# A change to a kernel

A Trainium2 kernel in raw Bass. Each change is traced through the code before it is run; then its result is given, and at the end why.

## The inputs

From the reference program:

~~~python
kernel_name = 'mk_adj_preln_d2_adj_r2_5f3689'
~~~

The reference program's inputs, by name, type and shape:

~~~text
x: float32 [4096, 128]
adj: float32 [4096, 4096]
L0_gnn_weight: float32 [128, 128]
L0_gnn_bias: float32 [128]
L1_gnn_context: float32 [4096, 256]
L1_gnn_W_common: float32 [128, 256]
L1_gnn_w_left: float32 [128]
L1_gnn_b_left: float32 []
L1_gnn_w_right: float32 [128]
L1_gnn_b_right: float32 []
~~~

## The kernel

This version passes the check below. Parts that the changes do not touch are left out, as marked.

~~~python
import math
from contextlib import ExitStack
import concourse.bass as bass
from concourse import mybir
F32 = mybir.dt.float32
F16 = mybir.dt.float16
BF16 = mybir.dt.bfloat16
I8 = mybir.dt.int8
I32 = mybir.dt.int32
F8 = mybir.dt.float8e4
ALU = mybir.AluOpType
ACT = mybir.ActivationFunctionType
AX_X = mybir.AxisListType.X
RMAX = bass.bass_isa.ReduceOp.max
P = 128
Q = 32
NQ = P // Q
L = 4
CH = L * P
XSLOTS = 4
W = L * NQ * 16
RH = L * NQ // 2
HB = 2
HALVES = L // HB
TSLOTS = 4
XT_AHEAD = 4
BESIDE = 8
HIGH_BY_ACT = 5
CLIPPED_BY_POOL = 2
LOW, HIGH = range(NQ // 2), range(NQ // 2, NQ)
MIN_NORM2 = 1e-30
MAX_NORM = 1.0 - 1e-5
ARTANH_RIM = 6.103033822758835
ARTANH_CLIP = 1.0 - 1e-7
LN_EPS = 1e-5
SLOPE = 0.2
SCALE = 4096.0
ONES = 2.0 ** -15 * (1.0 + 0x383838 / 2.0 ** 23)
EDGE_SCALE, EDGE_BIAS = -2.0 ** 60, 2.0 ** -80
class Steps:
    def __init__(self, eng, sem, base=0):
        self.eng, self.sem, self.base, self.n = eng, sem, base, 0
    def __call__(self, ins):
        self.n += 1
        ins.then_inc(self.sem, 1)
        self.eng.wait_ge(self.sem, self.base + self.n)
def bass_two_graph_layers(nc, x, adj, weight, bias, context, w_common, w_left, b_left, w_right, b_right, out):
    N, D = x.shape
    C = context.shape[1]
    NK = N // P
    NC = N // CH
    TH = NC * HALVES
    GW = 2 * D + 2
    assert D == P and NC % 2 == 0 and NC >= 4 and w_common.shape == (P, C)
    with ExitStack() as ctx:
        def sb(name, shape, dt):
            return ctx.enter_context(nc.sbuf_tensor(name, shape, dt))
        def sem(name):
            return ctx.enter_context(nc.semaphore(name))
        mask = sb("mask", [P, NC, NK, CH], I8)
        h2_room = sb("h2_room", [P, NK * D * 4], I8)
        XT_BYTES = NK * D * 4
        SLOTS = 4
# ... lines 64 to 66 left out
        room = sb("room", [P, max(phase_1_bytes, phase_2_bytes) + CH * 4], I8)
# ... lines 68 to 77 left out
        constants = sb("constants", [P, 5], F32)
        def view(tensor, offset, shape, dt):
            size = {F32: 4, F16: 2, I32: 4, I8: 1, F8: 1}[dt]
            n = 1
            for s in shape:
                n *= s
            v = tensor[:, offset:offset + n * size].bitcast(dt)
            if len(shape) == 2:
                v = v.rearrange("p (a b) -> p a b", a=shape[0])
            if len(shape) == 3:
                v = v.rearrange("p (a b c) -> p a b c", a=shape[0], b=shape[1])
            return v
        o = 0
        xt = view(room, o, [NK, D], F32)
        o += NK * D * 4
        loaded = view(room, o, [XSLOTS, RH, W], F32)
        o += XSLOTS * CH * L * 4
        turned = view(room, o, [TSLOTS, CH], F32)
        o = room.shape[1] - CH * 4
        support_T = view(room, o, [CH], F32)
        nl_at = XT_BYTES
        assert (NC - XSLOTS) % XSLOTS == 0
        nl_even = view(room, nl_at, [CH], F32)
        o = nl_at + CH * 4
        G = [None, None]
        for w in (0, 1):
            G[w] = view(room, o, [NK, GW], F16)
            o += NK * GW * 2
        slot_bytes = 2 * L * CH
        def halves_of(dt, shape):
            n = L * CH
            return ([view(room, at * slot_bytes + half * n, shape, dt) for at in range(SLOTS)] for half in (0, 1))
        signs_of, _ = halves_of(I8, [L, CH])
        neg_words, pos_words = halves_of(I32, [L * CH // 4])
        neg, pos = halves_of(F8, [L, CH])
# ... lines 113 to 120 left out
        y = view(h2_room, o, [L, D], F32)
        o += L * D * 4
        x1k = view(h2_room, o, [L, D], F32)
        nl = [nl_even, relu_u[:].rearrange("p l d -> p (l d)")]
        scratch = mask[:, :, :, :].rearrange("p c k i -> p (c k i)")
        place = [NC * NK * CH]
        def tmp(shape):
            n = 4
            for d in shape:
                n *= d
            place[0] -= n
            assert place[0] >= NK * CH
            return view(scratch, place[0], shape, F32)
        cx = tmp([NK, C])
        w_wide, Wc = tmp([2, P]), tmp([C])
        x_in, h, mx = tmp([NK, D]), tmp([NK, D]), tmp([NK, D + 1])
        W_in, WT, b_colv, hb_colv = tmp([D]), tmp([D + 1]), tmp([1]), tmp([1])
        bias_b, hb, b_sq = tmp([D]), tmp([D]), tmp([D])
        hT, fb = tmp([2, L * P]), tmp([XT_AHEAD, D])
        stats0, mv0 = tmp([NK, 6]), tmp([NK, 2])
        sv, table_cells = tmp([26, NK]), tmp([5])
        def products_in(t):
            return t.rearrange("p k d -> p (k d)")[:, 0:BESIDE * C].rearrange("p (k c) -> p k c", c=C)
        last_part = NK // BESIDE - 1
        first_products, products = products_in(x_in), products_in(cx[:, last_part * BESIDE:, :])
        spare_at = (NC - 2) * L * D * 4
        def late(shape):
            nonlocal spare_at
            at = spare_at
            spare_at += math.prod(shape) * 4
            assert spare_at <= NK * D * 4
            return view(h2_room, at, shape, F32)
        v_rows, lr, extreme, neg_l = late([2, C]), late([2, NK]), late([2]), late([NK])
        wlr, top_wide, neg_rows = late([4]), late([P]), late([NK])
        assert NK == Q
        ps = ctx.enter_context(nc.psum_tensor("ps", [P, 8, 512], F32))
        acc = [ps[:, 2 * n:2 * n + 2, 0:CH // 2] for n in (0, 1)]
        support, sq1, sq2 = (ps[:, n, :].rearrange("p (l d) -> p l d", l=L) for n in (5, 6, 7))
        ps_hT = [ps[:, 0, :], ps[:, 1, :]]
        ps_mx = [ps[:, n:n + 2, 0:2 * (D + 1)].rearrange("p n (a d) -> p n a d", a=2) for n in (2, 6)]
        ps_v, ps_W, ps_top = ps[:, 4, :], ps[:, 5, 0:P + 1], ps[:, 4, 0:P]
        nl_dram = nc.dram_tensor("neg_left", (NK, P), F32, kind="Internal").ap()
        weights_in, context_weights_in = sem("weights_in"), sem("context_weights_in")
        x_in_sem, cx_in = [sem(f"x_loaded_{s}") for s in range(NC)], [sem(f"context_loaded_{l}") for l in range(L)]
        zeroed, ident_made, powers_made = sem("ident_zeroed"), sem("ident_made"), sem("powers_made")
        adj_in = [sem(f"adj_loaded_{s}") for s in range(XSLOTS)]
        block_turned, block_multiplied, half_signed = sem("block_turned"), sem("block_multiplied"), sem("half_signed")
        dve_step, pool_step, weight_heads, weights_summed = (sem("dve_step"), sem("pool_step"), sem("weight_heads"),
                                                            sem("weights_summed"))
        bias_summed, bias_powers, bias_tanh, bias_ready = (sem("bias_summed"), sem("bias_powers"), sem("bias_tanh"),
                                                           sem("bias_ready"))
        small_turned, wt_copied, w_widened = sem("small_turned"), sem("wt_copied"), sem("w_widened")
# ... lines 173 to 176 left out
        roots_asked, roots_done = sem("roots_asked"), sem("roots_done")
        act_asked, act_done = sem("act_asked"), sem("act_done")
        tangent_scales, fb_ready, xt_ready = sem("tangent_scales"), sem("fb_ready"), sem("xt_ready")
# ... lines 180 to 192 left out
        nl_loaded = [sem("nl_loaded_even"), sem("nl_loaded_odd")]
# ... lines 194 to 202 left out
        def nodes(t):
            return t.rearrange("(l b s q) d -> s b q l d", b=NQ, l=L, q=Q)
        x_n, out_n = nodes(x), nodes(out)
        cx_l = context.rearrange("(l b s q) d -> l b q s d", b=NQ, l=L, q=Q)
        adj_n = adj.rearrange("(h r s q) (l b j) -> s l h b q r j", h=2, r=RH, q=Q, b=NQ, j=W)
        def load_tile(eng, c, tile, quarters):
            for b in quarters:
                eng.dma_start(loaded[b * Q:(b + 1) * Q, tile % XSLOTS],
                              adj_n[c, *run_and_half(c, tile), b]).then_inc(adj_in[tile % XSLOTS], 16)
        def run_and_half(c, tile):
            return (tile // 2, tile % 2) if isinstance(c, int) and c == 0 else (tile % L, tile // L)
        def blocks_of(c, unit):
            first = unit % L * 2 * L + run_and_half(c, unit // L)[0]
            return first, first + L
        tangent_order = [k for unit in range(NK) if unit // L % 2 == 0 for k in blocks_of(0, unit)]
        def pick(view_, c):
            if isinstance(c, int):
                return view_[c]
            v = view_[bass.ds(c, 1)]
            names = "abdefg"[:len(v.shape) - 1]
            return v.rearrange(f"z {' '.join(names)} -> (z {names[0]}) {' '.join(names[1:])}")
        def chunked(eng, chunk):
            chunk(0, 0)
            chunk(1, 1)
            with eng.Fori(1, NC // 2) as pair:
                chunk(pair * 2, 0)
                chunk(pair * 2 + 1, 1)
        def cols(t, start, n):
            return t[:, start:start + n] if isinstance(start, int) else t[:, bass.ds(start, n)]
        def nl_count(c, parity):
            if isinstance(c, int):
                return 16 * (c // 2 + 1)
            return c * 8 + (8 if parity else 16)
        def slot(c, g):
            return g % SLOTS
        def slot_free(eng, c, g):
            if g >= SLOTS:
                eng.wait_ge(parts_used, c * (NC - 1) + g - SLOTS + 1)
            elif not (isinstance(c, int) and c == 0):
                if g == SLOTS - 1:
                    eng.wait_ge(rows_summed, c * L)
                else:
                    eng.wait_ge(parts_used, c * (NC - 1) - (NC - 1) + g + SLOTS + 1)
        def compared_by_dve(c, g):
            return L if isinstance(c, int) and c == 0 and g == 0 else HB
        def by_l(t, l, j=None):
            v = t.rearrange("p (s l) d -> p l s d", l=L)[:, l]
            return v if j is None else v[:, j * L:(j + 1) * L]
        def four(g):
            return slice(g * L, (g + 1) * L)
        block = ctx.enter_context(nc.Block())
        @block.sync
        def _(sp):
            def load_x_in(g, blocks):
                for b in blocks:
                    sp.dma_start(x_in[b * Q:(b + 1) * Q, four(g)], x_n[g, b]).then_inc(x_in_sem[g], 16)
            for g in range(NC):
                load_x_in(g, LOW if g < HIGH_BY_ACT else range(NQ))
            for g in range(NC):
                sp.wait_ge(x_in_sem[g], 16 * NQ)
            def load_context():
                for l in range(L):
                    for b in range(NQ):
                        sp.dma_start(by_l(cx, l)[b * Q:(b + 1) * Q], cx_l[l, b]).then_inc(cx_in[l], 16)
            def load(c):
                for g in range(NC):
                    first_tiles = c == 0 and g < XSLOTS
                    if not first_tiles:
                        sp.wait_ge(block_turned, c * NK + L * (g - XSLOTS + 1))
                    load_tile(sp, c, g, (0, 2, 1, 3) if first_tiles else LOW)
                    if c == 0 and g == XSLOTS - 1:
                        load_context()
            def neg_left_row(c, parity):
                sp.dma_start(nl[parity], (nl_dram[c * L:(c + 1) * L] if isinstance(c, int) else
                                          nl_dram[bass.ds(c * L, L)]).rearrange("(a l) p -> a (l p)", a=1)
                             .broadcast_to([P, CH])).then_inc(nl_loaded[parity], 16)
            for c in range(NC):
                load(c)
            sp.wait_ge(nl_stored, 16 * NQ)
            sp.wait_ge(block_turned, NC * NK - (XSLOTS - 1) * L)
            neg_left_row(0, 0)
            def rows_out(p):
                os = pick(out_n, p)
                for b in range(NQ):
                    sp.dma_start(x1k[b * Q:(b + 1) * Q], os[b]).then_inc(x1_loaded, 16)
                sp.wait_ge(y_ready, p + 1)
                for b in range(NQ):
                    sp.dma_start(os[b], y[b * Q:(b + 1) * Q]).then_inc(out_stored, 16)
            def chunk_of_phase_2(c, parity):
                sp.wait_ge(parts_ready, c * NC - NC)
                neg_left_row(c, parity)
                rows_out(c - 2)
            sp.wait_ge(x1_ready, NC)
            neg_left_row(1, 1)
            sp.wait_ge(x1_stored, NC * 16 * NQ)
            sp.wait_ge(rest_ready, NK)
            sp.wait_ge(rest0_ready, NC)
            with sp.Fori(1, NC // 2) as pair:
                chunk_of_phase_2(pair * 2, 0)
                chunk_of_phase_2(pair * 2 + 1, 1)
            rows_out(NC - 2)
            for b in range(NQ):
                sp.dma_start(x1k[b * Q:(b + 1) * Q], out_n[NC - 1, b]).then_inc(x1_loaded, 16)
            for l in range(0, L, 2):
                sp.wait_ge(y_ready, NC + l // 2)
                for b in range(NQ):
                    sp.dma_start(out_n[NC - 1, b][:, l:l + 2], y[b * Q:(b + 1) * Q, l:l + 2]).then_inc(out_stored, 16)
            sp.wait_ge(out_stored, (NC + 1) * 16 * NQ)
        @block.gpsimd
        def _(pool):
# ... lines 313 to 327 left out
            def power(dst, src, exponent):
                n = src.shape[1]
                return nc.gpsimd.tensor_tensor(dst, src, exponent.broadcast_to([P, n]), ALU.pow)
            def square_h(g):
                pool.wait_ge(h_ready, g + 1)
                pool.wait_ge(clipped, g + 1)
                nc.gpsimd.tensor_tensor(x_in[:, four(g), :], h[:, four(g), :], h[:, four(g), :], ALU.mult).then_inc(
                    h_squared, 1)
            for g in range(NC):
# ... lines 337 to 350 left out
            def product_of(w, part):
                ks = slice(part * BESIDE, (part + 1) * BESIDE)
                room_of = first_products if part == last_part else products
                side(tt(room_of, cx[:, ks, :], v_rows[:, w, :].unsqueeze(1).broadcast_to([P, BESIDE, C]), ALU.mult))
            def sum_of(w, part):
                ks = slice(part * BESIDE, (part + 1) * BESIDE)
                room_of = first_products if part == last_part else products
                n = C // 2
                while n:
                    dst = room_of[:, :, 0:n] if n > 1 else lr[:, w, ks].unsqueeze(2)
                    side(tt(dst, room_of[:, :, 0:n], room_of[:, :, n:2 * n], ALU.add))
                    n //= 2
            def sums_and_rows():
                tt(r_col[:], lr[:, 1, :], wlr[:, 3:4].broadcast_to([P, NK]), ALU.add).then_inc(r_ready, 1)
                side(tt(lr[:, 0, :], lr[:, 0, :], wlr[:, 2:3].broadcast_to([P, NK]), ALU.add))
                tt(neg_l, constants[:, 2:3].broadcast_to([P, NK]), lr[:, 0, :], ALU.subtract).then_inc(neg_ready, 1)
            def store_rows():
                pool.wait_ge(neg_turned, 1)
                for b in range(NQ):
                    pool.dma_start(nl_dram[:, b * Q:(b + 1) * Q], neg_rows[b * Q:(b + 1) * Q]).then_inc(nl_stored, 16)
            def widen_largest():
                pool.wait_ge(top_ready, 1)
                nc.gpsimd.tensor_copy(top_wide, extreme[:, 0:1].broadcast_to([P, P])).then_inc(top_widened, 1)
            def exponents():
                pool.wait_ge(top_ready, 2)
                R = extreme[:, 1:2].broadcast_to([P, NK])
                side(tt(a_col, lr[:, 0, :], R, ALU.add))
                side(tt(s1_col, r_col[:], R, ALU.subtract))
                side(tt(b_col, a_col, constants[:, 0:1].broadcast_to([P, NK]), ALU.mult))
                side(tt(s0_col, s1_col, constants[:, 0:1].broadcast_to([P, NK]), ALU.mult))
                nc.gpsimd.tensor_scalar(lr[:, 0, :], a_col, 0.0, None, ALU.max)
                side(nc.gpsimd.tensor_scalar(neg_l, a_col, 0.0, SLOPE, ALU.min, ALU.mult))
                side(tt(lr[:, 0, :], lr[:, 0, :], neg_l, ALU.add))
                tt(a_col, a_col, lr[:, 0, :], ALU.subtract).then_inc(exponents_ready, 1)
                tt(b_col, b_col, lr[:, 0, :], ALU.subtract).then_inc(exponents_ready, 1)
            def scaled_weights():
                pool.wait_ge(exponentials_done, 1)
                two = factors[:, 2:4, :].rearrange("p a k -> p (a k)")
                tt(two, two, constants[:, 1:2].broadcast_to([P, 2 * NK]), ALU.mult).then_inc(factors_ready, 1)
            part_order = [last_part] + list(range(last_part))
            turns = [(w, part) for part in part_order for w in range(2)]
            def beside(n):
                w, part = turns[n // 2] if n < 2 * len(turns) else (None, None)
                if part is not None:
                    product_of(w, part) if n % 2 == 0 else sum_of(w, part)
                elif n == 2 * len(turns):
                    sums_and_rows()
                elif n == 2 * len(turns) + 1:
                    store_rows()
                elif n == 2 * len(turns) + 2:
                    widen_largest()
                elif n == 2 * len(turns) + 3:
                    exponents()
            def shrink(p):
                UI, RN, F, VN = (post[:, a:a + L] for a in (8, 12, 20, 24))
                pool.wait_ge(sums_ready, p + 1)
                chain = Steps(pool, post_step, p * POOL_POST)
                chain(nc.gpsimd.tensor_scalar(post[:, 0:8], post[:, 0:8], MIN_NORM2, None, ALU.max))
                chain(tt(post[:, 8:16], post[:, 0:8], powers[:], ALU.pow))
                chain(nc.gpsimd.tensor_scalar(F, UI, ARTANH_RIM, 1.0, ALU.mult, ALU.min))
                tt(VN, F, RN, ALU.mult).then_inc(shrunk_ready, 1)
                chain(tt(post[:, 16:20], post[:, 4:8], powers[:, 0:L], ALU.pow))
            def residual(p):
                INV, TH_, TF, CO = (post[:, a:a + L] for a in (16, 28, 32, 56))
                pool.wait_ge(tanh_ready, p + 1)
                chain = Steps(pool, post_step, p * POOL_POST + 4)
                chain(nc.gpsimd.tensor_scalar(TF, TH_, MAX_NORM, None, ALU.min))
                chain(tt(CO, TF, INV, ALU.mult))
                chain(tt(relu_u[:], relu_u[:], CO.unsqueeze(2).broadcast_to([P, L, D]), ALU.mult))
                pool.wait_ge(xk_loaded, p * (16 * NQ) + 16 * NQ)
                tt(xk[:], relu_u[:], xk[:], ALU.add).then_inc(x1_ready, 1)
            def affine(p):
                pool.wait_ge(var_ready, p + 1)
                chain = Steps(pool, post_step, p * POOL_POST + 7)
                nc.gpsimd.tensor_scalar(post[:, 44:48], mv[:, :, 0], -1.0, None, ALU.mult)
                chain(nc.gpsimd.tensor_scalar(post[:, 40:44], mv[:, :, 1], LN_EPS, None, ALU.add))
                chain(tt(post[:, 48:52], post[:, 40:44], powers[:, 0:L], ALU.pow))
                tt(post[:, 36:40], post[:, 44:48], post[:, 48:52], ALU.mult).then_inc(norm2_ready, 1)
            POOL_POST = 9
            def store_x1(p):
                pool.wait_ge(x1_ready, p + 1)
                for b in range(NQ):
                    pool.dma_start(out_n[p, b], xk[b * Q:(b + 1) * Q]).then_inc(x1_stored, 16)
            def load_x(p):
                if p:
                    pool.wait_ge(x1_stored, p * (16 * NQ))
                    pool.wait_ge(h2_ready, p)
                for b in range(NQ):
                    pool.dma_start(xk[b * Q:(b + 1) * Q], x_n[p, b]).then_inc(xk_loaded, 16)
            load_x(0)
            pool.wait_ge(v_copied, 1)
            for l in range(L):
                pool.wait_ge(cx_in[l], 16 * NQ)
            pool.wait_ge(xt_ready, NK)
            beside(0)
            beside(1)
            for p in range(NC - 1):
                shrink(p)
                beside(3 * p + 2)
                if p == NC - 2:
                    scaled_weights()
                residual(p)
                store_x1(p)
                beside(3 * p + 3)
                affine(p)
                beside(3 * p + 4)
                load_x(p + 1)
            pool.wait_ge(weight_cols, 1)
            for g in range(NC):
                ks, place_of = (slice(n * L, n * L + L) for n in (g, (g - 1) % NC))
                scaled, head, rest = h2[:, place_of, :], G[0][:, ks, 0:D], G[0][:, ks, D:2 * D]
                pool.wait_ge(h2_ready, g + 1)
# ... lines 463 to 477 left out
            def last_steps(c, parity):
                step = Steps(pool, pool_step, c)
                pool.wait_ge(recip_ready, c + 1)
                if not (isinstance(c, int) and c == 0):
                    pool.wait_ge(out_stored, c * (16 * NQ))
                step(nc.gpsimd.tensor_tensor(y, summed[:, :, 0:D], summed[:, :, D:2 * D], ALU.add))
                ins = nc.gpsimd.tensor_tensor(y, y, post[:, 52:52 + L].unsqueeze(2).broadcast_to([P, L, D]), ALU.mult)
                ins.then_inc(summed_read, 1)
                pool.wait_ge(y_relu, c + 1)
                pool.wait_ge(x1_loaded, c * (16 * NQ) + 16 * NQ)
                nc.gpsimd.tensor_tensor(y, y, x1k, ALU.add).then_inc(y_ready, 1)
            last_steps(0, 0)
# ... lines 490 to 495 left out
        def _(pe):
            pe.wait_ge(ident_made, 1)
            pe.wait_ge(weights_in, 16 * 3)
            def turn_h(g):
                pe.wait_ge(h_ready, g + 1)
                pe.wait_ge(clipped, g + 1)
                if g >= 2:
                    pe.wait_ge(hT_copied, g - 1)
                for n in range(L):
                    mm = pe.transpose(ps_hT[g % 2][:, n * P:(n + 1) * P], h[:, g * L + n, :], ident[:])
                mm.then_inc(hT_turned, 1)
            def times_W(g):
                pe.wait_ge(hT_copied, g + 1)
                if g == 0:
                    pe.wait_ge(wt_copied, 1)
                if g >= 2:
                    pe.wait_ge(mx_copied, g - 1)
                    pe.wait_ge(mx_squared, g - 1)
                for n in range(L):
                    mm = pe.matmul(ps_mx[g % 2][:, n // 2, n % 2, :], hT[:, g % 2, n * P:(n + 1) * P], WT, start=True,
                                   stop=True)
                mm.then_inc(mx_done, 1)
# ... lines 518 to 529 left out
            def turn_support(p):
                pe.wait_ge(support_copied, p + 1)
                if not (isinstance(p, int) and p == 0):
                    pe.wait_ge(relu_ready, p)
                    pe.wait_ge(u_squared, p)
                for l in range(L):
                    mm = pe.transpose(support[:, l, :], support_T[:, l * P:(l + 1) * P], ident[:])
                mm.then_inc(support_turned, 1)
            def product(c, parity):
# ... lines 539 to 541 left out
                for k in range(NK):
                    pe.wait_ge(block_turned, c * NK + k + 1)
                    if number and c == 0:
                        pe.wait_ge(xt_ready, tangent_order.index(blocks_of(c, k)[1]) + 1)
                    l, h = run_and_half(c, k // L)
                    for j in range(2):
                        mm = pe.matmul(acc[parity][:, h], xt[:, tangent_order.index(blocks_of(c, k)[j]), :],
                                       turned[:, k % TSLOTS, j * (CH // 2):(j + 1) * (CH // 2)],
                                       start=(l == 0 and k % L == 0 and j == 0),
                                       stop=(l == L - 1 and k % L == L - 1 and j == 1))
                    mm.then_inc(block_multiplied, 1)
                    if k == 2 and not (number and c == 0):
                        turn_support(c - 1)
                    if k == 0 and c == NC - 1:
                        pe.wait_ge(top_widened, 1)
                        pe.matmul(ps_top, top_wide, ident[:], start=True, stop=True).then_inc(top_spread, 1)
            for c_ in range(NC):
                product(c_, c_ % 2)
            turn_support(NC - 1)
            def attend(c, parity):
# ... lines 562 to 587 left out
        def _(act):
# ... lines 589 to 591 left out
            for g in range(HIGH_BY_ACT):
                for b in HIGH:
                    act.dma_start(x_in[b * Q:(b + 1) * Q, four(g)], x_n[g, b]).then_inc(x_in_sem[g], 16)
            def copy_hT(g):
                act.wait_ge(hT_turned, g + 1)
                if g >= 2:
                    act.wait_ge(mx_done, g - 1)
                nc.scalar.activation(hT[:, g % 2, :], ps_hT[g % 2], ACT.Copy).then_inc(hT_copied, 1)
            def copy_mx(g):
                act.wait_ge(mx_done, g + 1)
                nc.scalar.activation(mx[:, four(g), :].rearrange("p (n a) d -> p n a d", a=2), ps_mx[g % 2],
                                     ACT.Copy).then_inc(mx_copied, 1)
                act.wait_ge(h_squared, g + 1)
                nc.scalar.activation(h[:, four(g), :].rearrange("p (n a) d -> p n a d", a=2), ps_mx[g % 2][:, :, :, 0:D],
                                     ACT.Square).then_inc(mx_squared, 1)
# ... lines 607 to 617 left out
            for n, (asked, count, fn, row, rows, done) in enumerate((
# ... lines 619 to 621 left out
                nc.scalar.activation(table_cells[:, n:n + 1], powers[:, L:L + 1], fn)
                act.wait_ge(asked, count)
                nc.scalar.activation(sv[:, row:row + rows, :], sv[:, row:row + rows, :], fn).then_inc(done, 1)
                if n == 0:
                    act.wait_ge(v_made, 1)
                    nc.scalar.activation(v_rows.rearrange("p a b -> p (a b)"), ps_v, ACT.Copy).then_inc(v_copied, 1)
            def bias_part(n):
                if n >= XT_AHEAD:
                    act.wait_ge(xt_ready, n - XT_AHEAD + 1)
                k = tangent_order[n]
                nc.scalar.activation(fb[:, n % XT_AHEAD, :], hb, ACT.Copy, scale=sv[:, 14, k:k + 1]).then_inc(
                    fb_ready, 1)
            act.wait_ge(tangent_scales, 1)
            for n in range(XT_AHEAD):
                bias_part(n)
            def post_steps(p):
                row = p * L
                def copy():
                    act.wait_ge(block_multiplied, p * NK + NK)
                    if not (isinstance(p, int) and p == 0):
                        act.wait_ge(support_turned, p)
                    nc.scalar.activation(support_T[:].rearrange("p (h n) -> p h n", h=2), acc_of[0],
                                         ACT.Copy).then_inc(support_copied, 1)
                def squares():
                    act.wait_ge(relu_ready, p + 1)
                    nc.scalar.activation(sq1, support, ACT.Square).then_inc(u_squared, 1)
                    nc.scalar.activation(sq2, relu_u[:], ACT.Square).then_inc(relu_squared, 1)
                def tanh():
                    act.wait_ge(shrunk_ready, p + 1)
                    nc.scalar.activation(post[:, 28:32], post[:, 24:28], ACT.Tanh).then_inc(tanh_ready, 1)
                def normed():
                    act.wait_ge(norm2_ready, p + 1)
                    if isinstance(p, int) and p == NC - 1:
                        act.wait_ge(rest0_ready, 1)
                    for l in range(L):
                        dst = (h2[:, row + l, :] if isinstance(p, int) else
                               h2[:, bass.ds(row + l, 1), :].rearrange("p o d -> p (o d)"))
                        ins = nc.scalar.activation(dst, xk[:, l, :], ACT.Relu, bias=post[:, 36 + l:37 + l],
                                                   scale=post[:, 48 + l:49 + l])
                    ins.then_inc(h2_ready, 1)
                return copy, squares, tanh, normed
            acc_of = [None]
            def signs(c, parity):
                number = isinstance(c, int)
                acc_of[0] = acc[1 - parity]
                steps = {}
                if c >= 1:
                    copy, squares, tanh, _ = post_steps(c - 1)
                    steps = {0: copy, 4: squares, 9: tanh}
                if c >= 2:
                    steps[2] = post_steps(c - 2)[3]
                if c == NC - 1:
                    steps[7] = exponentials
                mc = mask[:, c].rearrange("p (s l) (h i) -> p l h s i", l=L, h=2)
                for half in range(TH):
                    act.wait_ge(block_turned, c * NK + HB * (half + 1))
                    slots = half % HALVES * HB
                    (l, h), s = run_and_half(c, half // HALVES), half % HALVES * L
                    nc.scalar.activation(mc[:, l, h, s:s + L],
# ... lines 681 to 683 left out
                    if number and c == 0:
                        for n in range(XT_AHEAD + half * HB, min(NK, XT_AHEAD + (half + 1) * HB)):
                            bias_part(n)
                    if half in steps:
                        steps[half]()
                    if half % HALVES == HALVES - 1:
                        tile = half // HALVES + XSLOTS
                        if tile < NC:
                            load_tile(act, c, tile, HIGH)
                        elif c < NC - 1:
                            load_tile(act, c + 1, tile - NC, HIGH)
            def exponentials():
                act.wait_ge(exponents_ready, 2)
                every = factors[:].rearrange("p a k -> p (a k)")
                nc.scalar.activation(every, every, ACT.Exp).then_inc(exponentials_done, 1)
            for c in range(NC):
                signs(c, c % 2)
# ... lines 701 to 705 left out
            def heads(g):
                act.wait_ge(h2_ready, g + 1)
                for k in range(g * L, g * L + L):
                    nc.scalar.activation(G[1][:, k, 0:D], h2[:, k, :], ACT.Copy,
                                         scale=s1_col[:, k:k + 1]).then_inc(head_ready, 1)
# ... lines 711 to 734 left out
            def relu_rows(p):
                act.wait_ge(summed_read, p + 1)
                nc.scalar.activation(y, y, ACT.Relu).then_inc(y_relu, 1)
            def scale_rows(p):
                for t in range(L):
                    act.wait_ge(rows_summed, p * L + t + 1)
                    if not (isinstance(p, int) and p == 0 and t < 2):
                        act.wait_ge(rows_taken, p * L + t - 1)
                    nc.scalar.activation(neg_part[:, t % 2, :], ps[:, 2 * t, 0:GW], ACT.Copy,
                                         scale=cols(b_col, p * L + t, 1)).then_inc(neg_scaled, 1)
# ... lines 745 to 747 left out
        def _(dve):
# ... lines 749 to 751 left out
            def stats_of_x(g):
                dve.wait_ge(x_in_sem[g], 16 * NQ)
                for k in range(g * L, (g + 1) * L):
                    ins = v.bn_stats(stats0[:, k, :], x_in[:, k, :])
                ins.then_inc(spread0_ready, 1)
            def means_of_x(g):
                dve.wait_ge(spread0_ready, g + 1)
                for k in range(g * L, (g + 1) * L):
                    ins = v.bn_aggr(mv0[:, k, :], stats0[:, k, :])
                ins.then_inc(mean0_ready, 1)
            def bias_squares():
                dve.wait_ge(weights_in, 16 * 3)
                step(v.tensor_tensor(b_sq, bias_b, bias_b, ALU.mult))
                step(v.reduce_sum(post[:, 0:1], b_sq, AX_X))
                v.tensor_scalar(post[:, 0:1], post[:, 0:1], MIN_NORM2, None, ALU.max).then_inc(bias_summed, 1)
            def bias_column():
                dve.wait_ge(bias_tanh, 1)
                step(v.scalar_tensor_tensor(out=post[:, 4:5], in0=post[:, 2:3], scalar=MAX_NORM, in1=post[:, 3:4],
                                            op0=ALU.min, op1=ALU.mult))
                v.tensor_scalar(hb_colv, b_colv, post[:, 4:5], None, ALU.mult).then_inc(bias_ready, 1)
            def bias_rows():
                step(v.tensor_scalar(hb, bias_b, post[:, 4:5], None, ALU.mult))
                step(v.tensor_tensor(b_sq, hb, hb, ALU.mult))
                v.reduce_sum(b2, b_sq, AX_X)
            def inverse_variances():
                dve.wait_ge(mean0_ready, NC)
                step(v.tensor_scalar(sv[:, 0, :], mv0[:, :, 1], LN_EPS, None, ALU.add))
                v.reciprocal(sv[:, 2, :], sv[:, 0, :])
            def turn_block(c, k):
                g, l = k // L, k % L
                if l == 0:
                    dve.wait_ge(adj_in[g % XSLOTS], c * (16 * NQ * NC // XSLOTS) + 16 * NQ * (g // XSLOTS + 1))
                if not (isinstance(c, int) and c == 0 and k < TSLOTS):
                    dve.wait_ge(block_multiplied, c * NK + k - TSLOTS + 1)
                    if k % HB == 0:
                        dve.wait_ge(half_signed, c * TH + (k - TSLOTS) // HB + 1)
                v.transpose(
                    turned[:, k % TSLOTS, :].rearrange("p (j r i) -> p j r i", j=2, r=RH),
                    loaded[:, g % XSLOTS, :, 2 * l * Q:2 * (l + 1) * Q].rearrange("p r (j q) -> p j r q", j=2)).then_inc(
                    block_turned, 1)
            def norms_of_h(g):
                dve.wait_ge(h_squared, g + 1)
                v.reduce_sum(sv[:, 7, four(g)], x_in[:, four(g), :], AX_X)
            def norms_of_mx(g):
                dve.wait_ge(mx_squared, g + 1)
                return v.reduce_sum(sv[:, 6, four(g)], h[:, four(g), :], AX_X)
            def clip(g):
                dve.wait_ge(mean0_ready, g + 1)
                for k in range(g * L + CLIPPED_BY_POOL, (g + 1) * L):
                    ins = v.tensor_scalar(h[:, k, :], x_in[:, k, :], mv0[:, k, 0:1], 0.0, ALU.subtract, ALU.max)
                ins.then_inc(clipped, 1)
# ... lines 803 to 827 left out
            MB = mx[:, :, D]
# ... lines 829 to 846 left out
            step(v.tensor_tensor(HN, sv[:, 7, :], sv[:, 2, :], ALU.mult))
            v.tensor_scalar(sv[:, 5:8, :], sv[:, 5:8, :], MIN_NORM2, None, ALU.max).then_inc(roots_asked, 1)
            turn_block(0, 0)
            dve.wait_ge(roots_done, 1)
# ... lines 851 to 858 left out
            XY = sv[:, 16, :]
            step(v.tensor_tensor(XY, P1, MB, ALU.mult))
            step(v.tensor_scalar(XY, XY, 2.0, 1.0, ALU.mult, ALU.add))
            A, B, DEN = sv[:, 17, :], sv[:, 18, :], sv[:, 19, :]
# ... lines 863 to 876 left out
            step(v.scalar_tensor_tensor(out=HN, in0=T2, scalar=b2, in1=T1, op0=ALU.mult, op1=ALU.add))
            v.tensor_scalar(HN, HN, MIN_NORM2, None, ALU.max).then_inc(roots_asked, 1)
            turn_block(0, 2)
            dve.wait_ge(roots_done, 2)
            step(v.reciprocal(sv[:, 24, :], HN))
            artanh_over(HN, sv[:, 24, :], T1, MAX_NORM, 3)
            v.tensor_tensor(T2, B, T1, ALU.mult)
            v.tensor_tensor(T1, A, T1, ALU.mult).then_inc(tangent_scales, 1)
            turn_block(0, 3)
            dve.wait_ge(tangent_scales, 1)
            def tangent(n):
                dve.wait_ge(fb_ready, n + 1)
                k = tangent_order[n]
                v.scalar_tensor_tensor(out=xt[:, n, :], in0=mx[:, k, 0:D], scalar=T1[:, k:k + 1],
                                       in1=fb[:, n % XT_AHEAD, :], op0=ALU.mult, op1=ALU.add).then_inc(xt_ready, 1)
            POST = 1
            def post_steps(p):
                first = isinstance(p, int) and p == 0
                chain = Steps(dve, dve_step, p * POST + step.n)
                def relu():
                    dve.wait_ge(support_turned, p + 1)
                    if not first:
                        dve.wait_ge(x1_ready, p)
                    v.tensor_scalar(relu_u[:], support, 0.0, None, ALU.max).then_inc(relu_ready, 1)
                def sums_u():
                    dve.wait_ge(u_squared, p + 1)
                    v.reduce_sum(post[:, 0:4], sq1, AX_X)
                def sums_relu():
                    dve.wait_ge(relu_squared, p + 1)
                    v.reduce_sum(post[:, 4:8], sq2, AX_X).then_inc(sums_ready, 1)
                def spread(ls):
                    if ls[0] == 0:
                        dve.wait_ge(x1_ready, p + 1)
                    for l in ls:
                        ins = v.bn_stats(stats[:, l, :], xk[:, l, :])
                    if ls[-1] == L - 1:
                        chain(ins)
                def variance():
                    v.memset(post[:, 61:62], 0.0)
                    for l in range(L):
                        ins = v.bn_aggr(mv[:, l, :], stats[:, l, :])
                    ins.then_inc(var_ready, 1)
                return {7: relu, 12: sums_u, 13: sums_relu, 28: lambda: spread((0, 1)), 29: lambda: spread((2, 3)),
                        30: variance}
            def turn(c, parity):
                number = isinstance(c, int)
                steps = {} if number and c == 0 else post_steps(c - 1)
                for k in range(NK):
                    if not (number and c == 0 and k < TSLOTS):
                        turn_block(c, k)
                    if number and c == 0 and k // L % 2 == 0:
                        for k_ in blocks_of(c, k):
                            tangent(tangent_order.index(k_))
                    if k in steps:
                        steps[k]()
                    if c == NC - 2 and k == 15:
                        dve.wait_ge(r_ready, 1)
                        v.reduce_max(extreme[:, 0:1], r_col[:], AX_X).then_inc(top_ready, 1)
                        dve.wait_ge(neg_ready, 1)
                        v.transpose(neg_rows, neg_l).then_inc(neg_turned, 1)
                    if c == NC - 1 and k == 3:
                        dve.wait_ge(top_spread, 1)
                        v.reduce_max(extreme[:, 1:2], ps_top, AX_X).then_inc(top_ready, 1)
            for c in range(NC):
                turn(c, c % 2)
            last = [f for _, f in sorted(post_steps(NC - 1).items())]
            def compare(c, parity, g):
                slot_free(dve, c, g)
                for kk in range(compared_by_dve(c, g)):
                    k = g * L + kk
                    ins = v.tensor_scalar(signs_of[slot(c, g)][:, kk, :], nl[parity], r_col[:, k:k + 1], -1.0,
                                          ALU.is_gt, ALU.mult)
                ins.then_inc(compared, 1)
            ones = constants[:, 3:4].bitcast(I32)
            def edges_of(c, g):
                return mask_words[:, c, g, :] if isinstance(c, int) else mask_words[:, bass.ds(c, 1), g, :].rearrange(
                    "p o w -> p (o w)")
            def part_neg(c, g):
                n = slot(c, g)
                dve.wait_ge(compared, c * NC + g + 1)
                if compared_by_dve(c, g) < L:
                    dve.wait_ge(signs_ready, c * NC + g)
                v.scalar_tensor_tensor(out=neg_words[n], in0=edges_of(c, g), scalar=ones, in1=neg_words[n],
                                       op0=ALU.bitwise_and, op1=ALU.bitwise_and).then_inc(coded, 1)
            def part_pos(c, g):
                n = slot(c, g)
                dve.wait_ge(coded, c * NC + g + 1)
                v.scalar_tensor_tensor(out=pos_words[n], in0=edges_of(c, g), scalar=ones, in1=neg_words[n],
                                       op0=ALU.bitwise_and, op1=ALU.bitwise_xor).then_inc(parts_ready, 1)
# ... lines 966 to 983 left out
            def rests(g):
                for k in range(g * L, g * L + L):
                    dve.wait_ge(head_ready, k + 1)
                    v.scalar_tensor_tensor(out=G[1][:, k, D:2 * D], in0=h2[:, k, :], scalar=s1_col[:, k:k + 1],
                                           in1=G[1][:, k, 0:D], op0=ALU.mult, op1=ALU.subtract).then_inc(
                        rest_ready, 1)
# ... lines 990 to 1009 left out
            def take(p, t):
                if t == 0 and not (isinstance(p, int) and p == 0):
                    dve.wait_ge(summed_read, p)
                dve.wait_ge(neg_scaled, p * L + t + 1)
                v.scalar_tensor_tensor(out=summed[:, t, :], in0=ps[:, 2 * t + 1, 0:GW],
                                       scalar=cols(a_col, p * L + t, 1), in1=neg_part[:, t % 2, :],
                                       op0=ALU.mult, op1=ALU.add).then_inc(rows_taken, 1)
            def take_rows(p):
                for t in range(L):
                    take(p, t)
                dve.wait_ge(rows_taken, p * L + L)
                v.tensor_tensor(post[:, 56:60], summed[:, :, 2 * D], summed[:, :, 2 * D + 1], ALU.add).then_inc(
                    weights_summed, 1)
                dve.wait_ge(weights_summed, p + 1)
                v.reciprocal(post[:, 52:56], post[:, 56:60]).then_inc(recip_ready, 1)
            chunked(dve, split)
            final = Steps(dve, final_step)
            for l in range(0, L, 2):
                take(NC - 1, l)
                take(NC - 1, l + 1)
                if l == 0:
                    dve.wait_ge(out_stored, (NC - 1) * (16 * NQ))
                two = slice(l, l + 2)
                dve.wait_ge(rows_taken, (NC - 1) * L + l + 2)
# ... lines 1034 to 1038 left out
                final(ins)
                dve.wait_ge(x1_loaded, NC * (16 * NQ))
                v.tensor_tensor(y[:, two], y[:, two], x1k[:, two], ALU.add).then_inc(y_ready, 1)
_INS = ['x', 'adj', 'L0_gnn_weight', 'L0_gnn_bias', 'L1_gnn_context', 'L1_gnn_W_common', 'L1_gnn_w_left',
        'L1_gnn_b_left', 'L1_gnn_w_right', 'L1_gnn_b_right']
_OUTS = [((4096, 128), 'float32')]
def kernel(**inputs):
# ... lines 1046 to 1051 left out
    for name in _INS:
# ... lines 1053 to 1056 left out
        args.append(nc.dram_tensor(f"in_{name}_dram", a.shape, _mybir.dt.from_np(a.dtype), kind="ExternalInput").ap())
    for i, (shape, dtype) in enumerate(_OUTS):
        dt = _mybir.dt.from_np(_np.dtype(dtype))
        args.append(nc.dram_tensor(f"out_{i}_dram", shape, dt, kind="ExternalOutput").ap())
# ... lines 1061 to 1064 left out
~~~

## The check

Each version is built for the chip and then run in the instruction-level simulator with its race detector on. The run must end, and the outputs must be finite and agree with the reference within bounds. A version can fail by a data race, a semaphore race, a deadlock, NaN or inf, wrong values, a read of memory that it has not written, or a refusal by the build. The simulator fills memory that was never written with NaN and refuses most reads of bytes that still belong to an earlier tile. The race detector takes semaphore waits and drains, with what follows from them, as order. Queue order serves between TensorE's matmuls and transposes, except in the row-tile case below; on another engine it does not order a compute instruction's write after an earlier compute instruction's read, whatever the distance. It also counts as data races, when nothing orders them, two engines on one PSUM bank and 32-partition quadrant, reads included; two matmuls from different row tiles of one tiling mode into one bank and quadrant; and two Pool instructions in which different Q7 cores both read or both write the same 16 partitions, the cores being counted from each operand's start partition. A wait on an engine's compute instruction covers its earlier compute instructions. Most reads of SBUF or PSUM bytes last written under another tensor's name are refused, padding included.

## Change 1, to the kernel above

~~~diff
--- before.py
+++ after.py
@@ -25,6 +25,7 @@
 TSLOTS = 4
 XT_AHEAD = 4
 BESIDE = 8
+BESIDE_FIRST = 8
 HIGH_BY_ACT = 5
 CLIPPED_BY_POOL = 2
 LOW, HIGH = range(NQ // 2), range(NQ // 2, NQ)
@@ -90,7 +91,7 @@
         o = 0
         xt = view(room, o, [NK, D], F32)
         o += NK * D * 4
-        loaded = view(room, o, [XSLOTS, RH, W], F32)
+        loaded = [view(room, o + n * RH * W * 4, [RH, W], F32) for n in range(XSLOTS)]
         o += XSLOTS * CH * L * 4
         turned = view(room, o, [TSLOTS, CH], F32)
         o = room.shape[1] - CH * 4
@@ -124,6 +125,15 @@
         nl = [nl_even, relu_u[:].rearrange("p l d -> p (l d)")]
         scratch = mask[:, :, :, :].rearrange("p c k i -> p (c k i)")
         place = [NC * NK * CH]
+        spare_loaded = [view(scratch, (NC - 1) * NK * CH + n * RH * W * 4, [RH, W], F32) for n in range(2)]
+        loaded += spare_loaded
+        tiles = (NC - 1) * NC
+        slot_of = [t % len(loaded) for t in range(tiles)]
+        slot_of += [n for n in slot_of[-len(loaded):] if n < XSLOTS] * 2
+        before = [max([u for u in range(t) if slot_of[u] == n], default=None) for t, n in enumerate(slot_of)]
+        behind = [min([u for u in range(t + 1, len(slot_of)) if slot_of[u] == n], default=None)
+                  for t, n in enumerate(slot_of)]
+        assert len(slot_of) == NC * NC and NK * CH == len(spare_loaded) * RH * W * 4
         def tmp(shape):
             n = 4
             for d in shape:
@@ -131,12 +141,13 @@
             place[0] -= n
             assert place[0] >= NK * CH
             return view(scratch, place[0], shape, F32)
+        h = tmp([NK, D])
         cx = tmp([NK, C])
         w_wide, Wc = tmp([2, P]), tmp([C])
-        x_in, h, mx = tmp([NK, D]), tmp([NK, D]), tmp([NK, D + 1])
+        x_in, mx = tmp([NK, D]), tmp([NK, D + 1])
         W_in, WT, b_colv, hb_colv = tmp([D]), tmp([D + 1]), tmp([1]), tmp([1])
         bias_b, hb, b_sq = tmp([D]), tmp([D]), tmp([D])
-        hT, fb = tmp([2, L * P]), tmp([XT_AHEAD, D])
+        hT = tmp([2, L * P])
         stats0, mv0 = tmp([NK, 6]), tmp([NK, 2])
         sv, table_cells = tmp([26, NK]), tmp([5])
         def products_in(t):
@@ -158,12 +169,13 @@
         support, sq1, sq2 = (ps[:, n, :].rearrange("p (l d) -> p l d", l=L) for n in (5, 6, 7))
         ps_hT = [ps[:, 0, :], ps[:, 1, :]]
         ps_mx = [ps[:, n:n + 2, 0:2 * (D + 1)].rearrange("p n (a d) -> p n a d", a=2) for n in (2, 6)]
+        fb = ps[:, 4:4 + XT_AHEAD, 0:D]
         ps_v, ps_W, ps_top = ps[:, 4, :], ps[:, 5, 0:P + 1], ps[:, 4, 0:P]
         nl_dram = nc.dram_tensor("neg_left", (NK, P), F32, kind="Internal").ap()
         weights_in, context_weights_in = sem("weights_in"), sem("context_weights_in")
         x_in_sem, cx_in = [sem(f"x_loaded_{s}") for s in range(NC)], [sem(f"context_loaded_{l}") for l in range(L)]
         zeroed, ident_made, powers_made = sem("ident_zeroed"), sem("ident_made"), sem("powers_made")
-        adj_in = [sem(f"adj_loaded_{s}") for s in range(XSLOTS)]
+        adj_in = [sem(f"adj_loaded_{s}") for s in range(len(loaded))]
         block_turned, block_multiplied, half_signed = sem("block_turned"), sem("block_multiplied"), sem("half_signed")
         dve_step, pool_step, weight_heads, weights_summed = (sem("dve_step"), sem("pool_step"), sem("weight_heads"),
                                                             sem("weights_summed"))
@@ -206,9 +218,9 @@
         cx_l = context.rearrange("(l b s q) d -> l b q s d", b=NQ, l=L, q=Q)
         adj_n = adj.rearrange("(h r s q) (l b j) -> s l h b q r j", h=2, r=RH, q=Q, b=NQ, j=W)
         def load_tile(eng, c, tile, quarters):
+            n = slot_of[c * NC + tile]
             for b in quarters:
-                eng.dma_start(loaded[b * Q:(b + 1) * Q, tile % XSLOTS],
-                              adj_n[c, *run_and_half(c, tile), b]).then_inc(adj_in[tile % XSLOTS], 16)
+                eng.dma_start(loaded[n][b * Q:(b + 1) * Q], adj_n[c, *run_and_half(c, tile), b]).then_inc(adj_in[n], 16)
         def run_and_half(c, tile):
             return (tile // 2, tile % 2) if isinstance(c, int) and c == 0 else (tile % L, tile // L)
         def blocks_of(c, unit):
@@ -266,12 +278,13 @@
                         sp.dma_start(by_l(cx, l)[b * Q:(b + 1) * Q], cx_l[l, b]).then_inc(cx_in[l], 16)
             def load(c):
                 for g in range(NC):
-                    first_tiles = c == 0 and g < XSLOTS
-                    if not first_tiles:
-                        sp.wait_ge(block_turned, c * NK + L * (g - XSLOTS + 1))
-                    load_tile(sp, c, g, (0, 2, 1, 3) if first_tiles else LOW)
-                    if c == 0 and g == XSLOTS - 1:
+                    if c == 0 and g == XSLOTS:
                         load_context()
+                        sp.wait_ge(roots_asked, 1)
+                    t = c * NC + g
+                    if before[t] is not None:
+                        sp.wait_ge(block_turned, L * (before[t] + 1))
+                    load_tile(sp, c, g, LOW if t >= len(loaded) else (0, 2, 1, 3))
             def neg_left_row(c, parity):
                 sp.dma_start(nl[parity], (nl_dram[c * L:(c + 1) * L] if isinstance(c, int) else
                                           nl_dram[bass.ds(c * L, L)]).rearrange("(a l) p -> a (l p)", a=1)
@@ -441,19 +454,19 @@
             pool.wait_ge(v_copied, 1)
             for l in range(L):
                 pool.wait_ge(cx_in[l], 16 * NQ)
-            pool.wait_ge(xt_ready, NK)
-            beside(0)
-            beside(1)
+            pool.wait_ge(tangent_scales, 1)
+            for n in range(BESIDE_FIRST):
+                beside(n)
             for p in range(NC - 1):
                 shrink(p)
-                beside(3 * p + 2)
+                beside(BESIDE_FIRST + 3 * p + 0)
                 if p == NC - 2:
                     scaled_weights()
                 residual(p)
                 store_x1(p)
-                beside(3 * p + 3)
+                beside(BESIDE_FIRST + 3 * p + 1)
                 affine(p)
-                beside(3 * p + 4)
+                beside(BESIDE_FIRST + 3 * p + 2)
                 load_x(p + 1)
             pool.wait_ge(weight_cols, 1)
             for g in range(NC):
@@ -552,7 +565,7 @@
                     mm.then_inc(block_multiplied, 1)
                     if k == 2 and not (number and c == 0):
                         turn_support(c - 1)
-                    if k == 0 and c == NC - 1:
+                    if k == 0 and c == NC // 2 + 1:
                         pe.wait_ge(top_widened, 1)
                         pe.matmul(ps_top, top_wide, ident[:], start=True, stop=True).then_inc(top_spread, 1)
             for c_ in range(NC):
@@ -670,7 +683,7 @@
                     steps = {0: copy, 4: squares, 9: tanh}
                 if c >= 2:
                     steps[2] = post_steps(c - 2)[3]
-                if c == NC - 1:
+                if c == NC - 2:
                     steps[7] = exponentials
                 mc = mask[:, c].rearrange("p (s l) (h i) -> p l h s i", l=L, h=2)
                 for half in range(TH):
@@ -687,11 +700,9 @@
                     if half in steps:
                         steps[half]()
                     if half % HALVES == HALVES - 1:
-                        tile = half // HALVES + XSLOTS
-                        if tile < NC:
-                            load_tile(act, c, tile, HIGH)
-                        elif c < NC - 1:
-                            load_tile(act, c + 1, tile - NC, HIGH)
+                        tile = behind[c * NC + half // HALVES]
+                        if tile is not None:
+                            load_tile(act, tile // NC, tile % NC, HIGH)
             def exponentials():
                 act.wait_ge(exponents_ready, 2)
                 every = factors[:].rearrange("p a k -> p (a k)")
@@ -780,15 +791,16 @@
             def turn_block(c, k):
                 g, l = k // L, k % L
                 if l == 0:
-                    dve.wait_ge(adj_in[g % XSLOTS], c * (16 * NQ * NC // XSLOTS) + 16 * NQ * (g // XSLOTS + 1))
+                    t = c * NC + g
+                    dve.wait_ge(adj_in[slot_of[t]], 16 * NQ * slot_of[:t + 1].count(slot_of[t]))
                 if not (isinstance(c, int) and c == 0 and k < TSLOTS):
                     dve.wait_ge(block_multiplied, c * NK + k - TSLOTS + 1)
                     if k % HB == 0:
                         dve.wait_ge(half_signed, c * TH + (k - TSLOTS) // HB + 1)
                 v.transpose(
                     turned[:, k % TSLOTS, :].rearrange("p (j r i) -> p j r i", j=2, r=RH),
-                    loaded[:, g % XSLOTS, :, 2 * l * Q:2 * (l + 1) * Q].rearrange("p r (j q) -> p j r q", j=2)).then_inc(
-                    block_turned, 1)
+                    loaded[slot_of[c * NC + g]][:, :, 2 * l * Q:2 * (l + 1) * Q].rearrange(
+                        "p r (j q) -> p j r q", j=2)).then_inc(block_turned, 1)
             def norms_of_h(g):
                 dve.wait_ge(h_squared, g + 1)
                 v.reduce_sum(sv[:, 7, four(g)], x_in[:, four(g), :], AX_X)
@@ -929,12 +941,12 @@
                             tangent(tangent_order.index(k_))
                     if k in steps:
                         steps[k]()
-                    if c == NC - 2 and k == 15:
+                    if c == NC // 2 and k == 15:
                         dve.wait_ge(r_ready, 1)
                         v.reduce_max(extreme[:, 0:1], r_col[:], AX_X).then_inc(top_ready, 1)
                         dve.wait_ge(neg_ready, 1)
                         v.transpose(neg_rows, neg_l).then_inc(neg_turned, 1)
-                    if c == NC - 1 and k == 3:
+                    if c == NC // 2 + 1 and k == 3:
                         dve.wait_ge(top_spread, 1)
                         v.reduce_max(extreme[:, 1:2], ps_top, AX_X).then_inc(top_ready, 1)
             for c in range(NC):
~~~

### Trace

1. Hunks in order.
- `BESIDE_FIRST = 8`: a new constant.
- `loaded` becomes a list of four 8192-byte views in `room`.
- `spare_loaded` adds two views in mask chunk 7. `slot_of`, `before` and `behind` schedule 64 tiles.
- `h` becomes the first `tmp`, so `cx`, `w_wide`, `Wc` and `x_in` move. `fb` leaves SBUF for PSUM banks 4 to 7, columns 0:128.
- `adj_in` has six semaphores, and `load_tile` indexes by `slot_of`.
- SP `load`: the first six tiles are loaded in full, the context goes out before tile 4, then comes a wait on `roots_asked`.
- Pool waits for `tangent_scales` instead of `xt_ready`, and eight `beside` calls run up front.
- `ps_top` moves to c = 5, `exponentials` to c = 6, and the DVE maxima to c = 4 and c = 5.
- ACT loads HIGH quarters through `behind`. `turn_block` waits on counts taken from `slot_of`.

2. Sizes. N = 4096 and D = 128 give NK = 32, NC = 8, CH = 512, RH = 8, W = 256. `ps_v` has 512 columns and is copied into `[2, C]`, so C = 256. One loaded slot is 8·256·4 = 8192 bytes. Mask is 131072 bytes, and chunk 7 starts at 114688. The two spare slots fill chunk 7 exactly.

3. Does a spare slot overwrite a live `h`? `h` takes 16384 bytes from the top, the same bytes. Tiles 4 and 5 are the first to use slots 4 and 5. SP issues them after `sp.wait_ge(roots_asked, 1)`. DVE raises that after `norms_of_mx`, which follows `mx_squared`. ACT's square into `h` follows `h_squared`, and PE's reads of `h` precede `hT_turned`. The printed accesses are ordered. Lines 803 to 876 are partly left out and are not judged.

4. Do the mask signs overwrite a live spare slot? The slots for t = 50..55 are 2, 3, 4, 5, 0, 1. The last spare tile is 53, fully turned at block 216. ACT's first write to chunk 7 waits for `block_turned` ≥ 7·32+2 = 226. Closed.

5. The moved temporaries. `cx` is at 81920..114688 (chunks 5 and 6), and `x_in` at 63488..79872 (chunks 3 and 4). `beside(0..3)` uses `x_in` and `cx` part 3, and `beside(4)` only then overwrites part 3. `shrink(0)` follows all eight, and ACT's `tanh` at c = 1 waits for `shrunk_ready`, so chunks 3 and 4 are written later. The remaining products end with n = 15 at p = 2, and ACT passes `tanh` for p = 3 at c = 4 before it writes chunk 5. Pool's new wait on `tangent_scales` still covers DVE's reads of `x_in` in `norms_of_h`.

6. `fb` in PSUM. ACT writes fp32. `scalar_tensor_tensor` has `mx` in SBUF and one PSUM tensor input, within the limit that the Trainium skill's PSUM page sets for VectorE. `bias_part(n)` waits for `xt_ready` n−3, which is tangent n−4, the last reader of that bank. `tangent(n)` waits for `fb_ready` n+1. So no bank is shared at one time.
ACT reads `ps_v` in bank 4 and later writes `fb` there, and queue order does not cover that pair. However, DVE waits for `roots_done` 2, whose instruction comes after the `v_copied` read, and only then raises `tangent_scales`, on which ACT waits. Closed.
PE's first `turn_support` writes bank 5 after product 0, whose waits on `xt_ready` reach 32. `squares` writes banks 6 and 7 after `relu_ready`. Closed.

7. Could the earlier maxima deadlock? n = 16 (`sums_and_rows`) runs at p = 2 after `affine(2)`, which needs `var_ready` 3 from DVE at c = 3, k = 30. DVE asks for `r_ready` at c = 4, k = 15. `store_rows` (n = 17) at p = 3 waits for `neg_turned` from there. `widen_largest` (n = 18) comes after `residual(3)`, whose tanh is ACT's at c = 4, half 9. PE at c = 5, k = 0 then writes `ps_top`, DVE at c = 5, k = 3 reads it, and `exponents` (n = 19) ends p = 3. ACT at c = 6, half 7 finds `exponents_ready`. No cycle. `v_rows` and its neighbours start at 12288 in `h2_room`, while the `h2` rows written by then end at or below that.

8. Tile schedule at the start. t = 0..5 are loaded in full by SP, four increments of 16 each. t = 6 has `before` 0: SP waits for `block_turned` 4, and ACT loads HIGH after tile 0. `turn_block` waits for 64·1, then 64·2 on slot 0. A middle trip, t = 30, is slot 0 with `before` 24, so SP waits for 100. The counts of different tiles on one semaphore are separated by the turn of the earlier tile. Closed.

9. Tile schedule at the end. `slot_of[-6:]` filtered to values below 4 gives [2, 3, 0, 1], repeated twice: t = 56..63 use 2, 3, 0, 1, 2, 3, 0, 1. So slot 0 holds tile 62 and slot 1 holds tile 63. In the old scheme slot 0's last tile was 60, turned at block 4·61 = 244.

10. Who else uses slot 0's bytes? `nl_at = XT_BYTES` = 16384, and `nl_even = view(room, nl_at, [CH], F32)` is bytes 16384..18432 of `room`. `loaded[0]` also starts at `NK * D * 4` = 16384. They overlap.

11. Does SP's wait before `neg_left_row(0, 0)` cover tile 62? It is still `sp.wait_ge(block_turned, NC * NK - (XSLOTS - 1) * L)` = 256 − 12 = 244, reached once tile 60 is turned. Tile 62 occupies blocks 249 to 252 as counts. SP issues tile 62's LOW quarters at count 4·59 = 236, and ACT issues its HIGH quarters after tile 58's signs. At count 244 DVE has not read slot 0 for tile 62, and nothing makes SP wait for `adj_in[0]`.

12. Could another wait close it? `nl_stored` comes from Pool's p = 3, long before. SP's own issue order does not help: the Trainium skill's DMA page says that two DMAs are not ordered by sharing a queue, only by the completion semaphore. DVE's `turn_block(7, 24..27)` waits for `adj_in[0]`, `block_multiplied` and `half_signed`, none of which speaks for the `nl_even` DMA. So the broadcast into 16384..18432 is unordered both with tile 62's loads and with DVE's transposes of the slot.

13. Forecast: everything up to the last chunk is ordered in the printed lines. Near block 244 the write of `nl_even` meets tile 62's loads and reads in slot 0 with no order on any schedule. Wrong adjacency values could follow, but the race is met first. The expected result is a data race in SBUF.

Verdict before the run: it fails with a data race (chance of passing: 4 in 100).

### Result

The version failed with a data race.

~~~text
RaceCondition: Single-core race (core 0)
WRITE(room) without proper synchronization with prior op WRITE(room) that updates adj_loaded_0 to 720, but this WRITE only waited on adj_loaded_0 >= 704. Both are SDMA packets (numbered per (queue, engine) ring, over the whole run, in the order their producers registered them): prior is packets on HWDGE queue of SP (qSPDynamicHW) engines 0,1,2,3,4,5,6,7,8,9,10,11,12,13,14,15 (#174 on engine 0); current is packets on HWDGE queue of SP (qSPDynamicHW) engines 0,1,2,3,4,5,6,7,8,9,10,11,12,13,14,15 (#178 on engine 0): the two DMAs spray these bytes over their engines differently (or the simulator d [cut]
Prior Instruction I-292 :  SP DMACopy wait:S[block_turned]>=236 out=[dt.float32@room_set+4096:[[14848, 32], [256, 8], [1, 256]]] in=[dt.float32@in_adj_dram_set+9308160:[[4096, 32], [1048576, 8], [1, 256]]] queue=qSPDynamicHW mode=Copy oob_is_err=True cce_op=AluOpType.bypass single_packet=False ant_dge_precooked=True  update:S[adj_loaded_0]+=16
Current Instruction I-299 :  SP DMACopy wait:S[block_turned]>=244 out=[dt.float32@room_set+4096:[[14848, 128], [1, 512]]] in=[dt.float32@neg_left_set:[[0, 128], [1, 512]]] queue=qSPDynamicHW mode=Copy oob_is_err=True cce_op=AluOpType.bypass single_packet=False ant_dge_precooked=True  update:S[nl_loaded_even]+=16
~~~

## Trying a fix

Steps 10 to 12 found this fault. I-292 is a LOW quarter of tile 62 into `loaded[0]`, its first increment making `adj_loaded_0` 720; I-299 is `neg_left_row(0, 0)`, whose wait for 244 implies only 704. The repair must wait for slot 0's last turn, count 252. The message is cut.

~~~diff
--- before.py
+++ after.py
@@ -293,5 +293,5 @@
                 load(c)
             sp.wait_ge(nl_stored, 16 * NQ)
-            sp.wait_ge(block_turned, NC * NK - (XSLOTS - 1) * L)
+            sp.wait_ge(block_turned, L * (max(t for t, n in enumerate(slot_of) if n == 0) + 1))
             neg_left_row(0, 0)
             def rows_out(p):
~~~

The last tile with slot 0 is 62, so the wait becomes 252. By then DVE has waited for `adj_loaded_0` at 768 and turned the whole slot, which orders both loads and reads before the broadcast. None of blocks 248 to 251 needs `nl_loaded_even`, so no cycle appears. The risk left is `G` over slots 0 to 3: tile 63 now lies in slot 1, under `G[0]`, and the setter of `weight_cols` is left out, though likely after the last signs. Chance of passing: 82 in 100.

The patched version passed the check.

The pass confirms that waiting for tile 62's last turn orders the broadcast; the patched version was not run on a chip. The patch cures the fault and keeps the whole change. It moves the wait before the broadcast eight blocks later, since 252 replaces 244. The forecast's word on `weight_cols` was a guess at left-out lines. The run shows no race on `G`, but does not print where the setter stands.

## Why change 1 failed

The Trainium skill's DMA page gives the deciding rule: a shared queue does not order two DMAs, and only the full completion count shows that the data has landed. Before the change, tile 60 was the last tile in slot 0, so the same fixed wait covered its loads and its turns.

A chip could be harmed. At the old count the row's bytes still have to be read by four turns. A row that lands after the tile's loads but before those turns destroys part of the tile, and a load that lands after the row destroys part of the row. Nothing in the code rules out either order.

The trace in hindsight. The forecast was right. Steps 9 to 12 decided it, and they hold: they find the slot's last tile, the overlap and the count that falls short. Step 3 rests partly on left-out lines, since the calls of `norms_of_h` and `norms_of_mx` are not printed, and the trace left those lines unjudged. The patched version changes one wait only, so its pass shows that the points of steps 3 to 8, on `h`, `cx`, `fb` and the early maxima, hide no fault that the check reports. The trace named no second fault, and none showed.

To carry over. When a change alters which tile is last in each load slot, recompute for every later buffer that aliases a slot whether its fixed wait count still covers that slot's last tile, both its load and its reads.
